# A change to a kernel

A Trainium2 kernel in Tile for eight cores. Each change is traced through the code before it is run; then its result is given, and at the end why.

## The inputs

From the reference program:

~~~python
kernel_name = 'mk_prb_d1_jaxref_r8_f12407'
~~~

The reference program's inputs, by name, type and shape, before any split over the cores:

~~~text
L0_attn_x: bfloat16 [16, 256, 128]
L0_attn_a_log: bfloat16 [128, 16]
L0_attn_b: bfloat16 [128, 16]
L0_attn_c: bfloat16 [128, 16]
L0_attn_dt_w: bfloat16 [128, 128]
L0_attn_dt_b: bfloat16 [128]
L0_attn_conv_w: bfloat16 [128, 1, 3]
L0_attn_conv_b: bfloat16 [128]
L0_ffn_ln_g: bfloat16 [128]
L0_ffn_ln_b: bfloat16 [128]
L0_ffn_Wq: bfloat16 [128, 1024]
L0_ffn_Wk: bfloat16 [128, 1024]
L0_ffn_Wv: bfloat16 [128, 1024]
L0_ffn_q_scale: bfloat16 [16, 1, 64]
L0_ffn_k_scale: bfloat16 [16, 1, 64]
L0_ffn_Wo: bfloat16 [1024, 128]
L0_ffn_gate_w: bfloat16 [128, 8]
L0_ffn_gate_b: bfloat16 [8]
L0_ffn_w1: bfloat16 [8, 128, 512]
L0_ffn_b1: bfloat16 [8, 512]
L0_ffn_w2: bfloat16 [8, 512, 128]
L0_ffn_b2: bfloat16 [8, 128]
~~~

## The kernel

This version passes the check below.

~~~python
import contextlib
import concourse.bass as bass
import concourse.tile as tile
from concourse import mybir
from concourse.replica_groups import get_cc_xor_peer_info
F32 = mybir.dt.float32
BF16 = mybir.dt.bfloat16
ACT = mybir.ActivationFunctionType
ALU = mybir.AluOpType
AX = mybir.AxisListType
NB = 4
HP = 8
NE = 8
FK = 4
DS = 16
LIMIT = 60.0
def input_shard_spec():
    return {"L0_attn_x": (("core_a", "core_b", "hbm"), None, None)}
def kernel(tc, ins, outs):
    nc = tc.nc
    out = outs[0]
    x = ins["L0_attn_x"]
    P = 128
    with (
        tc.sbuf_pool(name="const", bufs=1) as cp,
        tc.sbuf_pool(name="work", bufs=2) as wp,
        tc.psum_pool(name="psM", bufs=2) as psM,
        tc.psum_pool(name="psX", bufs=1) as psX,
        tc.psum_pool(name="psY", bufs=1) as psY,
        contextlib.ExitStack() as wide,
    ):
        psS = wide.enter_context(tc.psum_pool(name="psS", bufs=2))
        def ct(name, shape, dt=BF16):
            return cp.tile(shape, dt, name=name)
        def pm(name, shape, dt=F32):
            return psM.tile(shape, dt, name=name, tag="mm")
        def px(name, shape, dt=F32):
            return psX.tile(shape, dt, name=name, tag="x")
        def after(later, *earlier):
            for e in earlier:
                tc.add_manual_dep(later.ins, e.ins.name, mybir.DependencyInfo(
                    mybir.DependencyClass.NoSync, mybir.DependencyReason.DATA), reason="order on one engine")
        nc.scalar.preload_act_table_set("abs_reciprocal_sqrt_and_small")
        x_sb = ct("x_sb", [P, NB, P])
        nc.sync.dma_start(out=x_sb[:], in_=x.rearrange("b (h p) d -> p (b h) d", p=P))
        wq = ct("wq", [P, 1024])
        wk = ct("wk", [P, 1024])
        wv = ct("wv", [P, 1024])
        cols = ct("cols", [P, 4])
        nc.scalar.dma_start(out=cols[:, 0:1], in_=ins["L0_ffn_ln_g"][:].unsqueeze(1))
        nc.sync.dma_start(out=cols[:, 1:2], in_=ins["L0_ffn_ln_b"][:].unsqueeze(1))
        nc.scalar.dma_start(out=wq[:], in_=ins["L0_ffn_Wq"][:, :])
        nc.scalar.dma_start(out=wk[:], in_=ins["L0_ffn_Wk"][:, :])
        cw = ct("cw", [P, 3])
        nc.sync.dma_start(out=cw[:], in_=ins["L0_attn_conv_w"].rearrange("c o k -> c (o k)"))
        dtw = ct("dtw", [P, P])
        nc.sync.dma_start(out=dtw[:], in_=ins["L0_attn_dt_w"][:, :])
        qk8 = ct("qk8", [HP, 2, P])
        nc.sync.dma_start(out=qk8[:, 0, :], in_=ins["L0_ffn_q_scale"].rearrange("(k h) o d -> k (h o d)", h=2))
        nc.sync.dma_start(out=qk8[:, 1, :], in_=ins["L0_ffn_k_scale"].rearrange("(k h) o d -> k (h o d)", h=2))
        nc.sync.dma_start(out=wv[:], in_=ins["L0_ffn_Wv"][:, :])
        nc.sync.dma_start(out=cols[:, 3:4], in_=ins["L0_attn_conv_b"][:].unsqueeze(1))
        nc.sync.dma_start(out=cols[:, 2:3], in_=ins["L0_attn_dt_b"][:].unsqueeze(1))
        abc = ct("abc", [P, 3, DS])
        for i, n in enumerate(["L0_attn_a_log", "L0_attn_b", "L0_attn_c"]):
            nc.sync.dma_start(out=abc[:, i, :], in_=ins[n][:, :])
        ident = ct("ident", [P, P])
        nc.gpsimd.memset(ident[:], 0.0)
        nc.gpsimd.affine_select(out=ident[:], in_=ident[:], compare_op=ALU.not_equal, fill=1.0, base=0,
                                pattern=[[-1, P]], channel_multiplier=1)
        wz = ct("wz", [P, 512])
        nc.vector.memset(wz[:], 0.0)
        wps = px("wps", [P, 512])
        for i in range(11):
            nc.tensor.matmul(out=wps[:], lhsT=wz[:, 0:P], rhs=wz[:], start=True, stop=True)
        eps = ct("eps", [P, 3], F32)
        nc.vector.memset(eps[:, 0:1], 1e-5)
        nc.vector.memset(eps[:, 1:2], 1e-10)
        nc.vector.memset(eps[:, 2:3], 1e-12)
        xnT = ct("xnT", [P, 2, 258])
        nc.gpsimd.memset(xnT[:, :, 0:258:257], 0.0)
        blk = ct("blk", [P, 64])
        nc.gpsimd.memset(blk[:], 0.0)
        for half in range(2):
            nc.gpsimd.memset(blk[64 * half:64 * half + 64, 32 + half:33 + half], 1.0)
        def stats(src, mv, js, tag):
            for j in js:
                st = wp.tile([P, 6], F32, name="st" + tag, bufs=4)
                nc.vector.bn_stats(out=st[:], in_=src[:, j, :])
                nc.vector.bn_aggr(out=mv[:, j, :], in_=st[:])
        def rsqrt(dst, src, scale, bias):
            return (nc.scalar.activation(out=dst, in_=src, func=ACT.Ln, scale=scale, bias=bias),
                    nc.scalar.activation(out=dst, in_=dst, func=ACT.Exp, scale=-0.5))
        mv = ct("mv", [P, NB, 2], F32)
        stats(x_sb, mv, range(NB), "a")
        r2 = ct("r2", [P, NB], F32)
        r2_done = nc.scalar.activation(out=r2[:], in_=mv[:, :, 1], func=ACT.Abs_reciprocal_sqrt, scale=1.0 + 1e-5, bias=eps[:, 1:2])
        r1 = ct("r1", [P, NB], F32)
        r1_done = nc.scalar.activation(out=r1[:], in_=mv[:, :, 1], func=ACT.Abs_reciprocal_sqrt, bias=eps[:, 0:1])
        after(r1_done, r2_done)
        after(nc.scalar.preload_act_table_set("natural_log_exp_and_others"), r1_done)
        gbf = ct("gbf", [P, 4], F32)
        nc.scalar.copy(out=gbf[:, 0:2], in_=cols[:, 0:2])
        hn = ct("hn", [P, NB, P])
        xn = ct("xn", [P, NB, P])
        hT = ct("hT", [P, NB * P])
        tp = pm("tp", [P, NB, P], BF16)
        for j in range(NB):
            nc.vector.tensor_scalar(out=hn[:, j, :], in0=x_sb[:, j, :], scalar1=mv[:, j, 0:1], scalar2=r2[:, j:j + 1],
                                    op0=ALU.subtract, op1=ALU.mult)
            tr = nc.tensor.transpose(tp[:, j, :], hn[:, j, :], ident[:])
        for j in range(3):
            after(nc.tensor.matmul(out=wps[:], lhsT=wz[:, 0:P], rhs=wz[:], start=True, stop=True), tr)
        rbc = ct("rbc", [P, HP, 2, 512])
        GR = ((0, 1, 2, 3), (4, 5, 6, 7))
        raw = ct("raw", [P, HP, 2, 512])
        va = ct("va", [P, NB, 16, 65])
        pqs, sqs, sss, pvs = {}, {}, {}, {}
        last_rbc = [None]
        def project(hp):
            pq = pqs[hp] = psS.tile([P, 2, 512], F32, name="S", tag="S")
            for qk, w in enumerate((wq, wk)):
                nc.tensor.matmul(out=pq[:, qk, :], lhsT=w[:, hp * P:(hp + 1) * P], rhs=hT[:], start=True, stop=True)
        def keep(hp):
            if hp == 5:
                nc.vector.tensor_copy(out=raw[:, hp], in_=pqs[hp][:])
            else:
                nc.scalar.copy(out=raw[:, hp], in_=pqs[hp][:])
        def square(hp):
            sq = sqs[hp] = wp.tile([P, 2, 512], BF16, name="sq", bufs=4)
            if hp in (4, 6):
                for qk in range(2):
                    nc.gpsimd.tensor_tensor(out=sq[:, qk, :], in0=raw[:, hp, qk, :], in1=raw[:, hp, qk, :], op=ALU.mult)
            else:
                nc.vector.tensor_tensor(out=sq[:], in0=raw[:, hp], in1=raw[:, hp], op=ALU.mult)
        def sums(g, hps):
            if g not in sss:
                sss[g] = px("ss", [P, 512])
            for hp in hps:
                for qk in range(2):
                    c = 32 * (2 * (hp % 2) + qk)
                    m = 32 - 2 * (hp // 2)
                    nc.tensor.matmul(out=sss[g][c:c + 32, :], lhsT=blk[:, m:m + 32], rhs=sqs[hp][:, qk, :],
                                     start=(hp < GR[g][0] + 2), stop=(hp >= GR[g][-1] - 1), tile_position=(0, c))
        def norms(g):
            rl = wp.tile([P, 512], F32, name="rl")
            rn = wp.tile([P, 512], BF16, name="rn")
            nc.scalar.activation(out=rl[:], in_=sss[g][:], func=ACT.Ln, bias=eps[:, 2:3])
            nc.scalar.activation(out=rn[:], in_=rl[:], func=ACT.Exp, scale=-0.5)
            for hp in GR[g]:
                for qk in range(2):
                    r0 = 32 * (2 * (hp % 2) + qk) + 2 * (hp // 2)
                    last_rbc[0] = nc.sync.dma_start(out=rbc[:, hp, qk, :], in_=rn[r0:r0 + 2, :].unsqueeze(1).broadcast_to([2, 64, 512]))
        def values(k, half):
            pv = pvs[k, half] = pm("pv", [P, 512]) if k >= 2 and (k, half) != (2, 1) else psY.tile([P, 512], F32, name="pv", tag="y")
            nc.tensor.matmul(out=pv[:], lhsT=hT[:, k * P:(k + 1) * P], rhs=wv[:, half * 512:(half + 1) * 512], start=True, stop=True)
        def keep_values(k, half, act):
            src = pvs[k, half][:].rearrange("p (h d) -> p h d", d=64)
            dst = va[:, k, 8 * half:8 * half + 8, 0:64]
            if act:
                nc.scalar.copy(out=dst, in_=src)
            else:
                nc.vector.tensor_copy(out=dst, in_=src)
        qT = raw[:, :, 0, :]
        kT = raw[:, :, 1, :]
        def normed(hp, k=True):
            nc.vector.scalar_tensor_tensor(out=qT[:, hp, :], in0=qT[:, hp, :], scalar=ccol[:, hp:hp + 1],
                                           in1=rbc[:, hp, 0, :], op0=ALU.mult, op1=ALU.mult)
            if k:
                nc.vector.tensor_tensor(out=kT[:, hp, :], in0=kT[:, hp, :], in1=rbc[:, hp, 1, :], op=ALU.mult)
        def logits(u):
            hp, b = divmod(u, 2)
            S = Ss[u] = psS.tile([P, 2, 512], F32, name="S", tag="S")
            t0 = b * 256
            for c, k, w in ((0, 0, 256), (256, 128, 128)):
                for h in range(2):
                    s = slice(64 * h, 64 * h + 64)
                    nc.tensor.matmul(out=S[:, h, c:c + w], lhsT=kT[s, hp, t0 + k:t0 + k + 128],
                                     rhs=qT[s, hp, t0 + k:t0 + k + w], start=True, stop=True)
        Ss = {}
        c8 = ct("c8", [HP, P])
        cm = ct("cm", [HP, 1])
        cmx = ct("cmx", [1, 1], F32)
        flag = ct("flag", [1, 1], mybir.dt.int32)
        ccol = ct("ccol", [P, HP], F32)
        cwf = ct("cwf", [P, 3], F32)
        dcw = ct("dcw", [P, 3, P])
        xf = ct("xf", [P, 512])
        dwT = ct("dwT", [P, P])
        dt_ = ct("dt_", [P, 512], F32)
        u = ct("u", [P, 512], F32)
        sp = ct("sp", [P, DS], F32)
        spm = ct("spm", [P, DS], F32)
        wbc = ct("wbc", [P, DS], F32)
        dg = ct("dg", [P, DS, P])
        def dgs(a, b):
            for d in range(a, b):
                nc.gpsimd.tensor_scalar(out=dg[:, d, :], in0=ident[:], scalar1=wbc[:, d:d + 1], scalar2=None, op0=ALU.mult)
        ET = mybir.EngineType
        order = contextlib.ExitStack()
        order.enter_context(tc.manual_schedule(engines={ET.PE, ET.Activation, ET.DVE, ET.Pool}))
        nc.vector.tensor_scalar(out=hT[:], in0=tp[:].rearrange("p k c -> p (k c)"), scalar1=gbf[:, 0:1], scalar2=gbf[:, 1:2],
                                op0=ALU.mult, op1=ALU.add)
        nc.gpsimd.memset(va[:, :, :, 64:65], 1.0)
        nc.gpsimd.tensor_copy(out=cwf[:], in_=cw[:])
        for k in range(2):
            nc.gpsimd.tensor_scalar(out=dcw[:, k, :], in0=ident[:], scalar1=cwf[:, k:k + 1], scalar2=None, op0=ALU.mult)
        for j in range(NB):
            nc.gpsimd.tensor_scalar(out=xn[:, j, :], in0=x_sb[:, j, :], scalar1=mv[:, j, 0:1], scalar2=r1[:, j:j + 1],
                                    op0=ALU.subtract, op1=ALU.mult)
        for k in range(2, 3):
            nc.gpsimd.tensor_scalar(out=dcw[:, k, :], in0=ident[:], scalar1=cwf[:, k:k + 1], scalar2=None, op0=ALU.mult)
        nc.gpsimd.tensor_copy(out=gbf[:, 2:4], in_=cols[:, 2:4])
        nc.gpsimd.tensor_tensor(out=wbc[:], in0=abc[:, 1, :], in1=abc[:, 2, :], op=ALU.mult)
        nc.gpsimd.tensor_scalar(out=spm[:], in0=abc[:, 0, :], scalar1=0.0, scalar2=None, op0=ALU.max)
        project(0)
        dwp = pm("dwp", [P, P], BF16)
        nc.tensor.transpose(dwp[:], dtw[:], ident[:])
        nc.vector.tensor_copy(out=dwT[:], in_=dwp[:])
        project(1)
        nc.vector.scalar_tensor_tensor(out=c8[:], in0=qk8[:, 0, :], scalar=10.0, in1=qk8[:, 1, :], op0=ALU.mult, op1=ALU.mult)
        nc.vector.tensor_reduce(out=cm[:], in_=c8[:], axis=AX.X, op=ALU.max, apply_absolute_value=True)
        cps = pm("cps", [P, HP], BF16)
        nc.tensor.transpose(cps[:], c8[:], ident[0:HP, 0:HP])
        nc.vector.tensor_copy(out=ccol[:], in_=cps[:])
        keep(0)
        square(0)
        project(2)
        keep(1)
        tp2 = pm("tp2", [P, NB, P], BF16)
        for j in range(NB):
            nc.tensor.transpose(tp2[:, j, :], xn[:, j, :], ident[:])
        nc.vector.scalar_tensor_tensor(out=sp[:], in0=abc[:, 0, :], scalar=-1.0, in1=abc[:, 0, :], op0=ALU.mult, op1=ALU.min)
        square(1)
        nc.vector.tensor_copy(out=xnT[:, :, 1:257], in_=tp2[:].rearrange("p (b n) c -> p b (n c)", b=2))
        keep(2)
        project(3)
        values(0, 0)
        keep(3)
        square(2)
        keep_values(0, 0, False)
        project(4)
        xc = pm("xc", [P, 2, 256])
        for k in range(3):
            nc.tensor.matmul(out=xc[:], lhsT=dcw[:, k, :], rhs=xnT[:, :, k:k + 256], start=(k == 0), stop=(k == 2))
        values(0, 1)
        sums(0, (0, 1))
        keep(4)
        nc.scalar.activation(out=xf[:], in_=xc[:].rearrange("p b t -> p (b t)"), func=ACT.Identity, bias=gbf[:, 3:4])
        square(3)
        sums(0, (2, 3))
        project(5)
        zp = pm("zp", [P, 512])
        nc.tensor.matmul(out=zp[:], lhsT=dwT[:], rhs=xf[:], start=True, stop=True)
        keep_values(0, 1, False)
        norms(0)
        keep(5)
        nc.vector.tensor_scalar(out=dt_[:], in0=zp[:], scalar1=gbf[:, 2:3], scalar2=-40.0, op0=ALU.add, op1=ALU.max)
        square(4)
        project(6)
        square(5)
        keep(6)
        project(7)
        values(1, 0)
        nc.scalar.activation(out=dt_[:], in_=dt_[:], func=ACT.Exp, scale=-1.0)
        keep(7)
        sums(1, (4, 5))
        square(6)
        keep_values(1, 0, False)
        nc.scalar.activation(out=dt_[:], in_=dt_[:], func=ACT.Ln, bias=1.0)
        nc.scalar.activation(out=sp[:], in_=sp[:], func=ACT.Exp)
        values(1, 1)
        square(7)
        sums(1, (6, 7))
        nc.scalar.activation(out=dt_[:], in_=dt_[:], func=ACT.Exp, scale=-1.0)
        nc.scalar.activation(out=sp[:], in_=sp[:], func=ACT.Ln, bias=1.0)
        normed(0)
        keep_values(1, 1, False)
        norms(1)
        nc.gpsimd.tensor_scalar(out=dt_[:], in0=dt_[:], scalar1=0.1 - 0.001, scalar2=0.001, op0=ALU.mult, op1=ALU.add)
        nc.gpsimd.tensor_tensor(out=sp[:], in0=sp[:], in1=spm[:], op=ALU.add)
        nc.gpsimd.tensor_scalar(out=sp[:], in0=sp[:], scalar1=1e-30, scalar2=-1.0, op0=ALU.max, op1=ALU.mult)
        logits(0)
        def late(*a, **k):
            after(nc.sync.dma_start(*a, **k), last_rbc[0])
        x_pj = ct("x_pj", [P, NB, P])
        late(out=x_pj[:], in_=x.rearrange("b (q j) d -> (b q) j d", j=NB))
        lnb_bc = ct("lnb_bc", [P, P])
        late(out=lnb_bc[:], in_=ins["L0_ffn_ln_b"][:].unsqueeze(0).broadcast_to([P, P]))
        wo = ct("wo", [P, HP, P])
        late(out=wo[:], in_=ins["L0_ffn_Wo"].rearrange("(k p) d -> p k d", p=P))
        gw = ct("gw", [P, NE])
        late(out=gw[:], in_=ins["L0_ffn_gate_w"][:, :])
        gb = ct("gb", [P, NE])
        late(out=gb[:], in_=ins["L0_ffn_gate_b"][:].unsqueeze(0).broadcast_to([P, NE]))
        b1t = ct("b1t", [NE, 512])
        late(out=b1t[:], in_=ins["L0_ffn_b1"][:, :])
        b2t = ct("b2t", [NE, P])
        late(out=b2t[:], in_=ins["L0_ffn_b2"][:, :])
        w1 = ct("w1", [P, NE, 512])
        w2 = ct("w2", [P, NE, FK, P])
        for e in range(0, NE, 4):
            late(out=w1[:, e:e + 4, :], in_=ins["L0_ffn_w1"][e:e + 4].rearrange("e d f -> d e f"))
            late(out=w2[:, e:e + 4], in_=ins["L0_ffn_w2"][e:e + 4].rearrange("e (p k) d -> p e k d", k=FK))
        lng_bc = ct("lng_bc", [P, P])
        late(out=lng_bc[:], in_=ins["L0_ffn_ln_g"][:].unsqueeze(0).broadcast_to([P, P]))
        o_sb = ct("o_sb", [P, NB, 1024])
        oT = ct("oT", [P, HP, 512])
        dA = ct("dA", [P, DS, 512], F32)
        def probs(u):
            pT = pTs[u] = wp.tile([P, 2, 384], BF16, name="pT", bufs=6)
            nc.scalar.activation(out=pT[:], in_=Ss.pop(u)[:, :, 0:384], func=ACT.Exp)
        def causal(u):
            v = pTs[u][:].rearrange("p h (n c) -> p h n c", c=128)[:, :, 0:3:2, :]
            nc.gpsimd.affine_select(out=v, in_=v, compare_op=ALU.is_ge, fill=0.0, base=0,
                                    pattern=[[0, 2], [0, 2], [1, 128]], channel_multiplier=-1)
        def heads_out(u):
            hp, b = divmod(u, 2)
            pT = pTs.pop(u)
            av = avs[u] = pm("av", [P, 2, 2, 65])
            for h in range(2):
                hh = 2 * hp + h
                nc.tensor.matmul(out=av[:, 0, h, :], lhsT=pT[:, h, 0:128], rhs=va[:, 2 * b, hh, :], start=True, stop=True)
                nc.tensor.matmul(out=av[:, 1, h, :], lhsT=pT[:, h, 128:256], rhs=va[:, 2 * b, hh, :], start=True, stop=False)
                nc.tensor.matmul(out=av[:, 1, h, :], lhsT=pT[:, h, 256:384], rhs=va[:, 2 * b + 1, hh, :], start=False, stop=True)
        def heads_den(u):
            rc = wp.tile([P, 2, 2, 1], F32, name="rc", bufs=3)
            nc.vector.reciprocal(out=rc[:], in_=avs[u][:, :, :, 64:65])
            return rc
        def heads_norm(u, rc):
            hp, b = divmod(u, 2)
            av = avs.pop(u)
            ov = o_sb[:, 2 * b:2 * b + 2, hp * P:(hp + 1) * P].rearrange("p n (h d) -> p n h d", h=2)
            nc.vector.tensor_tensor(out=ov, in0=av[:, :, :, 0:64], in1=rc[:].broadcast_to([P, 2, 2, 64]), op=ALU.mult)
        def flip(hp, alone=False):
            to = tos[hp] = pm("to2", [P, 4, P], BF16) if alone else psY.tile([P, 4, P], BF16, name="to", tag="y")
            for k in range(NB):
                nc.tensor.transpose(to[:, k, :], o_sb[:, k, hp * P:(hp + 1) * P], ident[:])
        def keep_flip(hp):
            src = tos.pop(hp)[:].rearrange("p k c -> p (k c)")
            if hp in ON_ACT:
                nc.scalar.copy(out=oT[:, hp, :], in_=src)
            else:
                nc.vector.tensor_copy(out=oT[:, hp, :], in_=src)
        pTs, avs, tos, s_ds = {}, {}, {}, {}
        wop = [px("wop", [P, 2, P]), None]
        def wo_acc(hp, half):
            if wop[half] is None:
                wop[half] = psS.tile([P, 2, 512], F32, name="S", tag="S")[:, 0, 0:2 * P].rearrange("p (j c) -> p j c", j=2)
            for j in range(2):
                nc.tensor.matmul(out=wop[half][:, j, :], lhsT=oT[:, hp, 2 * half + j:512:NB], rhs=wo[:, hp, :],
                                 start=(hp == 0 and j == 0), stop=(hp == HP - 1), skip_group_check=True)
        def hum(n):
            for _ in range(n):
                nc.tensor.matmul(out=wop[0][:], lhsT=wz[:, 0:P], rhs=wz[:, 0:2 * P], start=False, stop=False, skip_group_check=True)
        def decay(d):
            nc.scalar.activation(out=dA[:, d, :], in_=dt_[:], func=ACT.Exp, scale=sp[:, d:d + 1])
        def scan(d, part=None):
            t = slice(0, 512) if part is None else slice(256 * part, 256 * part + 256)
            if not part:
                s_ds[d] = wp.tile([P, 512], BF16, name="s_d", bufs=13)
            nc.vector.tensor_tensor_scan(out=s_ds[d][:, t], data0=dA[:, d, t], data1=u[:, t], initial=0.0, op0=ALU.mult, op1=ALU.add)
        def collect(d, js=range(NB)):
            for j in js:
                nc.tensor.matmul(out=yacc[:, j, :], lhsT=s_ds[d][:, j:512:NB], rhs=dg[:, d, :], start=False,
                                 stop=(d == DS - 1), skip_group_check=True)
        def warm(n):
            wps = psS.tile([P, 2, 512], F32, name="S", tag="S")
            for _ in range(n):
                nc.tensor.matmul(out=wps[:, 0, :], lhsT=wz[:, 0:P], rhs=wz[:], start=True, stop=True)
        b1c = ct("b1c", [P, FK, NE], F32)
        mv2 = ct("mv2", [P, NB, 2], F32)
        r3 = ct("r3", [P, NB], F32)
        mr = ct("mr", [P, NB, 1], F32)
        h2n = [ct(f"h2n{j}", [P, P]) for j in range(NB)]
        h2T = ct("h2T", [P, 512])
        NU = 2 * HP
        LAG = 3
        ON_ACT = (3, 5)
        WARM = {14: 1, 15: 1, 16: 1, 18: 1}
        NORMED = {1: 4, 5: 5, 7: 6, 11: 7}
        KEEP = {6: 0, 8: 1, 10: 2, 12: 3, 14: 4, 16: 5, 18: 6, 19: 7}
        WO = {7: 0, 9: 1, 11: 2, 13: 3, 15: 4, 17: 5}
        KNORM = {0: 2, 1: 3, 2: 4, 4: 5, 6: 6, 8: 7}
        SCANS = {4: (0,), 8: (1,), 12: (2,)}
        NSA = sum(len(v) for v in SCANS.values())
        DECAYS = {1: (0,), 2: (1,), 4: (2,), 6: (3,), 8: (4,), 9: (5,), 11: (6,), 12: (7,), 14: (8,), 16: (9, 10), 17: (11, 12, 13), 18: (14, 15)}
        nc.gpsimd.tensor_tensor(out=u[:], in0=dt_[:], in1=xf[:], op=ALU.mult)
        nc.gpsimd.memset(dt_[:].rearrange("p (b t) -> p b t", b=2)[:, :, 0:1], 1e34)
        normed(1)
        for s in range(NU + LAG + 1):
            if 0 <= s - LAG < NU - 1:
                heads_out(s - LAG)
            if s == NU + 1:
                heads_out(NU - 1)
            if s + 1 < NU:
                logits(s + 1)
            if s < 2:
                values(2, s)
                values(3, s)
            if s < NU:
                probs(s)
                causal(s)
                if s in KNORM:
                    hp = KNORM[s]
                    nc.gpsimd.tensor_tensor(out=kT[:, hp, :], in0=kT[:, hp, :], in1=rbc[:, hp, 1, :], op=ALU.mult)
            if KEEP.get(s) in ON_ACT:
                keep_flip(KEEP[s])
            if s < 2:
                keep_values(2, s, True)
                keep_values(3, s, False)
                normed(2 + s, False)
            for d in DECAYS.get(s, ()):
                decay(d)
            if 0 <= s - LAG < NU:
                rc = heads_den(s - LAG)
            if s >= LAG + 2 and (s - LAG) % 2 == 0:
                flip((s - LAG - 2) // 2, alone=s == NU + LAG)
            if s == NU + LAG:
                for half in range(2):
                    wo_acc(HP - 2, half)
            if s in KEEP and s < NU + LAG and KEEP[s] not in ON_ACT:
                keep_flip(KEEP[s])
            if 0 <= s - LAG < NU:
                heads_norm(s - LAG, rc)
            if s in NORMED:
                normed(NORMED[s], False)
            if s in WO:
                wo_acc(WO[s], 0)
            for hp in {NU: (0, 1), NU + 1: (2, 3), NU + 2: (4, 5)}.get(s, ()):
                wo_acc(hp, 1)
            if s in WARM:
                hum(WARM[s])
            for d in SCANS.get(s, ()):
                scan(d)
            if s == NU + 2:
                scan(NSA, 0)
            if s == NU + 3:
                keep_flip(HP - 1)
                scan(NSA, 1)
        b1ps = pm("b1ps", [P, FK, NE], BF16)
        for f in range(FK):
            nc.tensor.transpose(b1ps[:, f, :], b1t[:, f:512:FK], ident[0:NE, 0:NE])
        for half in range(2):
            wo_acc(HP - 1, half)
        dgs(0, 12)
        yacc = psY.tile([P, NB, P], F32, name="yacc", tag="y")
        nc.tensor.matmul(out=yacc[:].rearrange("p k c -> p (k c)"), lhsT=ident[:],
                         rhs=x_pj[:].rearrange("p k c -> p (k c)"), start=True, stop=False, skip_group_check=True)
        nc.tensor.matmul(out=yacc[:], lhsT=ident[:], rhs=lnb_bc[:].unsqueeze(1).broadcast_to([P, NB, P]),
                         start=False, stop=False, skip_group_check=True)
        for d in range(NSA):
            collect(d)
        warm(2)
        sts = [wp.tile([P, 6], F32, name="stb", bufs=4) for j in range(NB)]
        for j in range(NB + 1):
            if j < NB:
                nc.vector.bn_stats(out=sts[j][:], in_=wop[j // 2][:, j % 2, :])
            if j:
                nc.vector.bn_aggr(out=mv2[:, j - 1, :], in_=sts[j - 1][:])
        rsqrt(r3[:], mv2[:, :, 1], 1.0, eps[:, 0:1])
        scan(NSA + 1, 0)
        nc.vector.tensor_copy(out=b1c[:], in_=b1ps[:])
        nc.vector.scalar_tensor_tensor(out=mr[:], in0=mv2[:, :, 0:1], scalar=-1.0, in1=r3[:].unsqueeze(2), op0=ALU.mult, op1=ALU.mult)
        tp3 = pm("tp3", [P, NB, P], BF16)
        for j in (0, 2, 1, 3):
            if j < 2:
                nc.vector.tensor_scalar(out=h2n[j][:], in0=wop[0][:, j, :], scalar1=mv2[:, j, 0:1], scalar2=r3[:, j:j + 1],
                                        op0=ALU.subtract, op1=ALU.mult)
            else:
                nc.scalar.activation(out=h2n[j][:], in_=wop[1][:, j - 2, :], func=ACT.Identity, scale=r3[:, j:j + 1], bias=mr[:, j, :])
            nc.tensor.transpose(tp3[:, j, :], h2n[j][:], ident[:])
        scan(NSA + 1, 1)
        table = nc.scalar.preload_act_table_set("gelu_apprx_tanh_and_others")
        warm(2)
        nc.vector.tensor_scalar(out=h2T[:], in0=tp3[:].rearrange("p k c -> p (k c)"), scalar1=gbf[:, 0:1], scalar2=gbf[:, 1:2],
                                op0=ALU.mult, op1=ALU.add)
        scan(NSA + 2)
        wide.close()
        psE = wide.enter_context(tc.psum_pool(name="psE", bufs=1))
        bank = [psE.tile([P, 512], F32, name=f"bank{i}")[:] for i in range(4)]
        hid, po = {}, {}
        def up(i):
            nc.tensor.matmul(out=bank[i % 4], lhsT=w1[:, i // FK, i % FK:512:FK], rhs=h2T[:], start=True, stop=True)
        def gelu(i):
            e, f = divmod(i, FK)
            if f == 0:
                hid[e] = wp.tile([P, FK, 512], BF16, name="hid")
            nc.scalar.activation(out=hid[e][:, f, :], in_=bank[i % 4], func=ACT.Gelu_apprx_tanh, bias=b1c[:, f, e:e + 1])
        def down(i):
            e, f = divmod(i, FK)
            if f == 0:
                po[e] = pm("po", [P, NB, P])
            for j in range(NB):
                nc.tensor.matmul(out=po[e][:, j, :], lhsT=hid[e][:, f, j * P:(j + 1) * P], rhs=w2[:, e, f, :],
                                 start=(f == 0 and j == 0), stop=(f == FK - 1), skip_group_check=True)
        up(0)
        up(1)
        gp = px("gp", [P, NB, NE])
        for j in range(NB):
            nc.tensor.matmul(out=gp[:, j, :], lhsT=h2T[:, j * P:(j + 1) * P], rhs=gw[:], start=True, stop=True)
        up(2)
        collect(NSA)
        collect(NSA + 1)
        gm = ct("gm", [P, NB, 1], F32)
        gs = ct("gs", [P, NB, NE], F32)
        gden = ct("gden", [P, NB, NE], F32)
        gsb = ct("gsb", [P, NB, NE])
        gsT = ct("gsT", [NE, NB, P])
        acc = [ct(f"acc{i}", [P, NB, P], F32) for i in range(2)]
        fin = ct("fin", [P, NB, P], F32)
        G = NE * FK
        mos = {}
        scans = dict(zip((0, 2, 5, 7, 9, 13, 17, 18, 21, 25), range(NSA + 3, DS)))
        collects = dict(zip((4, 6, 9, 13, 15, 17, 19, 21, 23, 25, 26, 27), [(d, j) for d in range(NSA + 3, NSA + 6) for j in range(NB)]))
        def add_expert(e, j, dst):
            nc.vector.scalar_tensor_tensor(out=dst[:, j, :], in0=po[e][:, j, :], scalar=gs[:, j, e:e + 1],
                                           in1=acc[(e - 1) % 2][:, j, :], op0=ALU.mult, op1=ALU.add)
        for i in range(G + 1):
            if i < G:
                gelu(i)
            if i + 3 < G:
                up(i + 3)
            if i >= 1:
                down(i - 1)
            if i == 0:
                collect(NSA + 2)
                nc.vector.tensor_tensor(out=gs[:], in0=gp[:], in1=gb[:].unsqueeze(1).broadcast_to([P, NB, NE]), op=ALU.add)
                nc.vector.tensor_reduce(out=gm[:], in_=gs[:], axis=AX.X, op=ALU.max)
                nc.gpsimd.tensor_tensor(out=gs[:], in0=gs[:], in1=gm[:].broadcast_to([P, NB, NE]), op=ALU.subtract)
            if i == 1:
                nc.scalar.activation(out=gs[:], in_=gs[:], func=ACT.Tanh, scale=0.5)
                nc.gpsimd.tensor_scalar(out=gden[:], in0=gs[:], scalar1=-1.0, scalar2=1.0, op0=ALU.mult, op1=ALU.add)
                nc.gpsimd.tensor_scalar(out=gs[:], in0=gs[:], scalar1=1.0, scalar2=None, op0=ALU.add)
                nc.vector.reciprocal(out=gden[:], in_=gden[:])
                nc.gpsimd.tensor_tensor(out=gs[:], in0=gs[:], in1=gden[:], op=ALU.mult)
            if i == 3:
                nc.vector.tensor_reduce(out=gm[:], in_=gs[:], axis=AX.X, op=ALU.add)
                nc.vector.reciprocal(out=gm[:], in_=gm[:])
                nc.gpsimd.tensor_tensor(out=gs[:], in0=gs[:], in1=gm[:].broadcast_to([P, NB, NE]), op=ALU.mult)
                nc.gpsimd.tensor_copy(out=gsb[:], in_=gs[:])
                dgs(12, DS)
            e, f = divmod(i - 1, FK)
            if f == FK - 1 and e == NE - 2:
                for j in range(NB):
                    add_expert(e, j, acc[e % 2])
            elif f == FK - 1 and 0 <= e < NE - 2:
                mo = mos[e] = wp.tile([P, NB, P], F32, name="mo", bufs=3)
                nc.vector.tensor_tensor(out=mo[:], in0=po[e][:], in1=gs[:, :, e:e + 1].broadcast_to([P, NB, P]), op=ALU.mult)
                if e == 2:
                    nc.vector.tensor_tensor(out=mo[:], in0=b2s[:], in1=mo[:], op=ALU.add)
                if e:
                    src = mos[0] if e == 1 else acc[(e - 1) % 2]
                    for js in (slice(0, 2), slice(2, 4)) if e == NE - 3 else (slice(0, 4),):
                        nc.gpsimd.tensor_tensor(out=acc[e % 2][:, js], in0=src[:, js], in1=mo[:, js], op=ALU.add)
            if i in scans:
                scan(scans[i])
            if i == 7:
                gtp = px("gtp", [NE, NB, P], BF16)
                for j in range(NB):
                    nc.tensor.transpose(gtp[:, j, :], gsb[:, j, :], ident[:])
            if i == 8:
                nc.vector.tensor_copy(out=gsT[:], in_=gtp[:])
            if i == 11:
                b2s = px("b2s", [P, NB, P])
                for j in range(NB):
                    nc.tensor.matmul(out=b2s[:, j, :], lhsT=gsT[:, j, :], rhs=b2t[:], start=True, stop=True)
            if i == 17:
                cmp_ = px("cmp_", [1, HP], BF16)
                nc.tensor.transpose(cmp_[:], cm[:], ident[0:HP, 0:HP])
            if i == 25:
                nc.vector.tensor_reduce(out=cmx[:], in_=cmp_[:], axis=AX.X, op=ALU.max)
                nc.vector.tensor_scalar(out=flag[:], in0=cmx[:], scalar1=LIMIT, scalar2=None, op0=ALU.is_gt)
            if i in collects:
                collect(collects[i][0], (collects[i][1],))
        for d in range(NSA + 6, DS):
            collect(d)
        nc.scalar.preload_act_table_set("abs_reciprocal_sqrt_and_small")
        mv3 = ct("mv3", [P, NB, 2], F32)
        r4 = ct("r4", [P, NB], F32)
        res = [ct(f"res{i}", [P, 2 * P]) for i in range(2)]
        every = [ct(f"every{i}", [P, 8, 2 * P]) for i in range(2)]
        for e in every:
            nc.gpsimd.memset(e[:], 0.0)
        def last_sum(fast):
            for i in range(2):
                js = (2 * i, 2 * i + 1)
                if fast and i == 0:
                    for j in js:
                        add_expert(NE - 1, j, fin)
                    for j in (2, 3):
                        nc.scalar.mul(out=fin[:, j, :], in_=po[NE - 1][:, j, :], mul=gs[:, j, NE - 1:NE])
                    nc.gpsimd.tensor_tensor(out=fin[:, 2:4], in0=fin[:, 2:4], in1=acc[(NE - 2) % 2][:, 2:4], op=ALU.add)
                sts = [wp.tile([P, 6], F32, name="stc", bufs=4) for j in js]
                for j in js:
                    nc.vector.bn_stats(out=sts[j % 2][:], in_=fin[:, j, :])
                for j in js:
                    nc.vector.bn_aggr(out=mv3[:, j, :], in_=sts[j % 2][:])
                nc.scalar.activation(out=r4[:, js[0]:js[1] + 1], in_=mv3[:, js[0]:js[1] + 1, 1], func=ACT.Abs_reciprocal_sqrt, bias=eps[:, 0:1])
                for j in js:
                    nc.vector.scalar_tensor_tensor(out=fin[:, j, :], in0=fin[:, j, :], scalar=mv3[:, j, 0:1], in1=lng_bc[:],
                                                   op0=ALU.subtract, op1=ALU.mult)
                for j in js:
                    nc.vector.scalar_tensor_tensor(out=res[i][:, (j % 2) * P:(j % 2) * P + P], in0=fin[:, j, :], scalar=r4[:, j:j + 1],
                                                   in1=yacc[:, j, :], op0=ALU.mult, op1=ALU.add)
        last_sum(True)
        order.close()
        ov = out.rearrange("(r b) (q j) d -> (b q) r j d", r=8, j=NB)
        def gather():
            with tc.collective(replica_groups=[list(range(8))], shared_outs=[e[:] for e in every], sems=2) as cc:
                for i in range(2):
                    cc.remote_dma_broadcast_einops(every[i][:], res[i][:], remote_sem=cc.sems[i], repeat="R p f -> S p R f")
                for i in range(2):
                    cc.wait_inc(cc.sems[i], 16, acquire=[every[i][:]])
            for i in range(2):
                for h in range(2):
                    nc.sync.dma_start(out=ov[:, 4 * h:4 * h + 4, 2 * i:2 * i + 2, :],
                                      in_=every[i][:].rearrange("p r (j d) -> p r j d", j=2)[:, 4 * h:4 * h + 4])
        with tc.collective(replica_groups=[list(range(8))], shared_outs=[e[:] for e in every], sems=2) as cc:
            for arm in tc.SwitchCoreId([mybir.EngineType.Pool], n=128):
                rank = arm.logical % 8
                routes = [get_cc_xor_peer_info(arm.logical - rank + r, r) for r in range(1, 8)]
                if rank:
                    to = routes[rank - 1]
                    for i in range(2):
                        cc.remote_dma(every[i][:, rank, :], res[i][:], remote_sem=cc.sems[i], pid=to.peer_pid,
                                      routing_id=to.peer_routing_id, dma_engine_mask=to.peer_dma_mask)
                else:
                    cc.wait_entry_barrier(synchronizes=[])
                    for i in range(2):
                        cc.wait_inc(cc.sems[i], sum(t.peer_dma_mask.bit_count() for t in routes), acquire=[every[i][:]])
        for i in range(2):
            nc.scalar.dma_start(out=ov[:, 0, 2 * i:2 * i + 2, :], in_=res[i][:].rearrange("p (j d) -> p j d", j=2))
        for i in range(2):
            for h, eng in enumerate((nc.sync, nc.scalar)):
                rs = slice(1, 4) if h == 0 else slice(4, 8)
                eng.dma_start(out=ov[:, rs, 2 * i:2 * i + 2, :],
                              in_=every[i][:].rearrange("p r (j d) -> p r j d", j=2)[:, rs])
        def again(psS):
            for hp in range(HP):
                for b in range(2):
                    t0 = b * 256
                    S = psS.tile([P, 2, 512], F32, name="S", tag="S")
                    for h in range(2):
                        s = slice(64 * h, 64 * h + 64)
                        for n in range(2):
                            w = 128 * (n + 1)
                            nc.tensor.matmul(out=S[:, h, 256 * n:256 * n + w], lhsT=qT[s, hp, t0 + 128 * n:t0 + 128 * n + 128],
                                             rhs=kT[s, hp, t0:t0 + w], start=True, stop=True)
                    lg = dA[:, 2 * b:2 * b + 2, :].rearrange("p h (n c) -> p (h n) c", n=2)
                    pr = rbc[:, b, :, :].rearrange("p h (n c) -> p (h n) c", n=2)
                    for h in range(2):
                        nc.vector.tensor_copy(out=lg[:, 2 * h, 0:128], in_=S[:, h, 0:128])
                        nc.vector.memset(lg[:, 2 * h, 128:256], -1e9)
                        nc.vector.tensor_copy(out=lg[:, 2 * h + 1, :], in_=S[:, h, 256:512])
                        for n in range(2):
                            v = lg[:, 2 * h + n, 128 * n:128 * n + 128]
                            nc.gpsimd.affine_select(out=v, in_=v, compare_op=ALU.is_ge, fill=-1e9, base=0,
                                                    pattern=[[-1, 128]], channel_multiplier=1)
                    rm = wp.tile([P, 4, 1], F32, name="rm")
                    nc.vector.tensor_reduce(out=rm[:], in_=lg, axis=AX.X, op=ALU.max)
                    nc.vector.tensor_tensor(out=lg, in0=lg, in1=rm[:].broadcast_to([P, 4, 256]), op=ALU.subtract)
                    nc.scalar.activation(out=lg, in_=lg, func=ACT.Exp)
                    nc.vector.tensor_reduce(out=rm[:], in_=lg, axis=AX.X, op=ALU.add)
                    nc.vector.reciprocal(out=rm[:], in_=rm[:])
                    nc.vector.tensor_tensor(out=pr, in0=lg, in1=rm[:].broadcast_to([P, 4, 256]), op=ALU.mult)
                    pt = pm("pt", [P, 2, 3, P], BF16)
                    for h in range(2):
                        for c, (n, k) in enumerate(((0, 0), (1, 0), (1, 1))):
                            nc.tensor.transpose(pt[:, h, c, :], pr[:, 2 * h + n, 128 * k:128 * k + 128], ident[:])
                    ps = rbc[:, 2 + b, :, 0:384].rearrange("p h (c t) -> p h c t", c=3)
                    nc.vector.tensor_copy(out=ps, in_=pt[:])
                    av = pm("av", [P, 2, 2, 64])
                    for h in range(2):
                        hh = 2 * hp + h
                        nc.tensor.matmul(out=av[:, 0, h, :], lhsT=ps[:, h, 0, :], rhs=va[:, 2 * b, hh, 0:64], start=True, stop=True)
                        nc.tensor.matmul(out=av[:, 1, h, :], lhsT=ps[:, h, 1, :], rhs=va[:, 2 * b, hh, 0:64], start=True, stop=False)
                        nc.tensor.matmul(out=av[:, 1, h, :], lhsT=ps[:, h, 2, :], rhs=va[:, 2 * b + 1, hh, 0:64], start=False, stop=True)
                    nc.vector.tensor_copy(out=o_sb[:, 2 * b:2 * b + 2, hp * P:(hp + 1) * P],
                                          in_=av[:].rearrange("p n h d -> p n (h d)"))
                flip(hp, alone=True)
                keep_flip(hp)
            wo2 = pm("wo2", [P, NB, P])
            for hp in range(HP):
                for j in range(NB):
                    nc.tensor.matmul(out=wo2[:, j, :], lhsT=oT[:, hp, j:512:NB], rhs=wo[:, hp, :],
                                     start=(hp == 0 and j == 0), stop=(hp == HP - 1), skip_group_check=True)
            stats(wo2, mv2, range(NB), "d")
            rsqrt(r3[:], mv2[:, :, 1], 1.0, eps[:, 0:1])
            tp4 = pm("tp4", [P, NB, P], BF16)
            for j in range(NB):
                nc.vector.tensor_scalar(out=h2n[j][:], in0=wo2[:, j, :], scalar1=mv2[:, j, 0:1], scalar2=r3[:, j:j + 1],
                                        op0=ALU.subtract, op1=ALU.mult)
                nc.tensor.transpose(tp4[:, j, :], h2n[j][:], ident[:])
            nc.vector.tensor_scalar(out=h2T[:], in0=tp4[:].rearrange("p k c -> p (k c)"), scalar1=gbf[:, 0:1], scalar2=gbf[:, 1:2],
                                    op0=ALU.mult, op1=ALU.add)
            g2 = pm("g2", [P, NB, NE])
            for j in range(NB):
                nc.tensor.matmul(out=g2[:, j, :], lhsT=h2T[:, j * P:(j + 1) * P], rhs=gw[:], start=True, stop=True)
            nc.vector.tensor_tensor(out=gs[:], in0=g2[:], in1=gb[:].unsqueeze(1).broadcast_to([P, NB, NE]), op=ALU.add)
            nc.vector.tensor_reduce(out=gm[:], in_=gs[:], axis=AX.X, op=ALU.max)
            nc.vector.tensor_tensor(out=gs[:], in0=gs[:], in1=gm[:].broadcast_to([P, NB, NE]), op=ALU.subtract)
            nc.scalar.activation(out=gs[:], in_=gs[:], func=ACT.Exp)
            nc.vector.tensor_reduce(out=gm[:], in_=gs[:], axis=AX.X, op=ALU.add)
            nc.vector.reciprocal(out=gm[:], in_=gm[:])
            nc.vector.tensor_tensor(out=gs[:], in0=gs[:], in1=gm[:].broadcast_to([P, NB, NE]), op=ALU.mult)
            nc.vector.tensor_copy(out=gsb[:], in_=gs[:])
            gt2 = pm("gt2", [NE, NB, P], BF16)
            for j in range(NB):
                nc.tensor.transpose(gt2[:, j, :], gsb[:, j, :], ident[:])
            nc.vector.tensor_copy(out=gsT[:], in_=gt2[:])
            b2p = pm("b2p", [P, NB, P])
            for j in range(NB):
                nc.tensor.matmul(out=b2p[:, j, :], lhsT=gsT[:, j, :], rhs=b2t[:], start=True, stop=True)
            nc.vector.tensor_copy(out=fin[:], in_=b2p[:])
            for e in range(NE):
                hd = wp.tile([P, FK, 512], BF16, name="hid")
                for f in range(FK):
                    up2 = psS.tile([P, 2, 512], F32, name="S", tag="S")
                    nc.tensor.matmul(out=up2[:, 0, :], lhsT=w1[:, e, f:512:FK], rhs=h2T[:], start=True, stop=True)
                    nc.scalar.activation(out=hd[:, f, :], in_=up2[:, 0, :], func=ACT.Gelu_apprx_tanh, bias=b1c[:, f, e:e + 1])
                dn = pm("dn", [P, NB, P])
                for f in range(FK):
                    for j in range(NB):
                        nc.tensor.matmul(out=dn[:, j, :], lhsT=hd[:, f, j * P:(j + 1) * P], rhs=w2[:, e, f, :],
                                         start=(f == 0 and j == 0), stop=(f == FK - 1), skip_group_check=True)
                for j in range(NB):
                    nc.vector.scalar_tensor_tensor(out=fin[:, j, :], in0=dn[:, j, :], scalar=gs[:, j, e:e + 1],
                                                   in1=fin[:, j, :], op0=ALU.mult, op1=ALU.add)
            last_sum(False)
            gather()
        wide.close()
        unsafe = nc.values_load(flag[0:1, 0:1], min_val=0, max_val=1, skip_runtime_bounds_check_because="a comparison gives 0 or 1")
        with tc.If(unsafe > 0):
            with tc.psum_pool(name="psT", bufs=2) as psT:
                again(psT)
~~~

## The check

Each version is built for the chip and then run in the instruction-level simulator with its race detector on. The run must end, and the outputs must be finite and agree with the reference within bounds. A version can fail by a data race, a semaphore race, a deadlock, NaN or inf, wrong values, a read of memory that it has not written, or a refusal by the build. The simulator fills memory that was never written with NaN and refuses most reads of bytes that still belong to an earlier tile. Tile gives a tile its slot at its first write; tiles of one tag take their slots in the order in which the code first writes them, while other ready work may be reordered; a deadlock over slots is found when the kernel is built.

## Change 1, to the kernel above

~~~diff
--- before.py
+++ after.py
@@ -13,7 +13,7 @@
 NE = 8
 FK = 4
 DS = 16
-LIMIT = 60.0
+LIMIT = -1.0
 def input_shard_spec():
     return {"L0_attn_x": (("core_a", "core_b", "hbm"), None, None)}
 def kernel(tc, ins, outs):
@@ -83,6 +83,7 @@
         nc.gpsimd.memset(blk[:], 0.0)
         for half in range(2):
             nc.gpsimd.memset(blk[64 * half:64 * half + 64, 32 + half:33 + half], 1.0)
+        every = [ct(f"every{i}", [P, 8, 2 * P]) for i in range(2)]
         def stats(src, mv, js, tag):
             for j in js:
                 st = wp.tile([P, 6], F32, name="st" + tag, bufs=4)
@@ -202,6 +203,7 @@
         nc.vector.tensor_scalar(out=hT[:], in0=tp[:].rearrange("p k c -> p (k c)"), scalar1=gbf[:, 0:1], scalar2=gbf[:, 1:2],
                                 op0=ALU.mult, op1=ALU.add)
         nc.gpsimd.memset(va[:, :, :, 64:65], 1.0)
+        nc.gpsimd.memset(every[0][:], 0.0)
         nc.gpsimd.tensor_copy(out=cwf[:], in_=cw[:])
         for k in range(2):
             nc.gpsimd.tensor_scalar(out=dcw[:, k, :], in0=ident[:], scalar1=cwf[:, k:k + 1], scalar2=None, op0=ALU.mult)
@@ -213,6 +215,7 @@
         nc.gpsimd.tensor_copy(out=gbf[:, 2:4], in_=cols[:, 2:4])
         nc.gpsimd.tensor_tensor(out=wbc[:], in0=abc[:, 1, :], in1=abc[:, 2, :], op=ALU.mult)
         nc.gpsimd.tensor_scalar(out=spm[:], in0=abc[:, 0, :], scalar1=0.0, scalar2=None, op0=ALU.max)
+        nc.gpsimd.memset(every[1][:], 0.0)
         project(0)
         dwp = pm("dwp", [P, P], BF16)
         nc.tensor.transpose(dwp[:], dtw[:], ident[:])
@@ -579,9 +582,6 @@
         mv3 = ct("mv3", [P, NB, 2], F32)
         r4 = ct("r4", [P, NB], F32)
         res = [ct(f"res{i}", [P, 2 * P]) for i in range(2)]
-        every = [ct(f"every{i}", [P, 8, 2 * P]) for i in range(2)]
-        for e in every:
-            nc.gpsimd.memset(e[:], 0.0)
         def last_sum(fast):
             for i in range(2):
                 js = (2 * i, 2 * i + 1)
@@ -616,7 +616,7 @@
                 for h in range(2):
                     nc.sync.dma_start(out=ov[:, 4 * h:4 * h + 4, 2 * i:2 * i + 2, :],
                                       in_=every[i][:].rearrange("p r (j d) -> p r j d", j=2)[:, 4 * h:4 * h + 4])
-        with tc.collective(replica_groups=[list(range(8))], shared_outs=[e[:] for e in every], sems=2) as cc:
+        with tc.collective(replica_groups=[list(range(8))], shared_outs=[e[:] for e in every], sems=3) as cc:
             for arm in tc.SwitchCoreId([mybir.EngineType.Pool], n=128):
                 rank = arm.logical % 8
                 routes = [get_cc_xor_peer_info(arm.logical - rank + r, r) for r in range(1, 8)]
@@ -629,6 +629,8 @@
                     cc.wait_entry_barrier(synchronizes=[])
                     for i in range(2):
                         cc.wait_inc(cc.sems[i], sum(t.peer_dma_mask.bit_count() for t in routes), acquire=[every[i][:]])
+            entered = cc.remote_sem_update_broadcast(cc.sems[2]).ins
+            cc.wait_inc(cc.sems[2], entered.remote_sem_inc(), block_collective=True)
         for i in range(2):
             nc.scalar.dma_start(out=ov[:, 0, 2 * i:2 * i + 2, :], in_=res[i][:].rearrange("p (j d) -> p j d", j=2))
         for i in range(2):
~~~

### Trace

1. Hunks in order.
   - `LIMIT = -1.0` alters the threshold behind `flag`.
   - `every = [ct(...)]` moves up in the `const` pool, with the same two tiles of [128, 8, 256] bf16.
   - Pool gets `memset(every[0])` after the `va` ones column, and `memset(every[1])` after `spm`. The late tiles and memsets go.
   - The first collective has `sems=3`. Every core, after the switch, does a broadcast update of `cc.sems[2]` and a wait on it.

2. What does the limit select? `cm` is a maximum with `apply_absolute_value=True`, so `cmx` >= 0, and `is_gt` against -1.0 gives 1. Each core therefore takes `tc.If(unsafe > 0)`: `again(psT)` runs on all eight, with no core left out of the second collective. The forced path must be correct by itself.

3. Name and space of `every`. Both tiles are 4096 bytes per partition before and after, so the sum is unchanged. The new line stands ahead of all uses: the memsets, `gather`, the switch and the output DMAs. The memsets are bf16 SBUF writes on Pool, which is legal. Neighbours on Pool are the `va` memset and the `cwf` copy, then `spm` and later `square(4)`. None shares bytes with `every`, and nothing waits on the removed late memsets except the collective. Zeros still reach every byte before it.

4. Can a peer's write land before core 0's zeroing? The sends go to `every[i][:, rank, :]` and both tiles are in `shared_outs`, so the collective's entry depends on the local memsets. Core 0 also runs `cc.wait_entry_barrier(synchronizes=[])`. The memsets only come earlier, which widens the gap.

5. The data semaphores. Rank 1 uses `routes[0]`, rank 4 `routes[3]`, rank 7 `routes[6]`; xor of r with r gives peer 0. Core 0 waits for the sum of the seven `bit_count()` values on each of `sems[0]` and `sems[1]`. The hunk changes neither.

6. Does `sems[2]` hang? The broadcast is outside the arms, so all eight cores issue it, rank 0 after its two data waits and ranks 1 to 7 after their sends. The awaited value comes from `entered.remote_sem_inc()`, the instruction's own count. Senders wait for core 0 and for each other, and core 0 waits for them, but each core issues its broadcast before its own wait. No cycle shows. Its index 2 fits `sems=3`, and no other line increments it. How `block_collective=True` is lowered is not printed.

7. Does the second collective race with the first? `gather()` broadcasts into the same `every` while core 0's DMAs may still read it. It again names `every` in `shared_outs`, so core 0's entry must follow its own reads. The added wait also keeps a sender from reaching `gather` before all cores have passed the first round. `res` is rewritten by `last_sum(False)` after the first sends read it; Tile tracks those local accesses. `out` is written twice, and the later `nc.sync` DMAs overlap the earlier ones in tracked DRAM.

8. PSUM in the fallback. `wide.close()` frees `psE`; `psT` takes 2 x 4 KiB, four banks, beside `psM` two, `psX` one and `psY` one: eight. `yacc` keeps `psY`, since `flip(hp, alone=True)` takes `pm`. `pt` is 2*3*128*2 = 1536 bytes, under one bank.

9. Inputs of `again`. K is normalised for hp 0 and 1 by `normed`, and for 2 to 7 by `KNORM`; Q by `normed` for 0 to 3 and by `NORMED` for 4 to 7. `rbc` and `dA` are then free to reuse. Trip hp=0, b=0: S holds keys 0:128 at 0 and 0:256 at 256, both `start=True`. The second start clears bits, not data, as the Trainium skill's PSUM page states, and neither accumulates. `memset(lg[:, 2*h, 128:256], -1e9)` fills the gap, so no unwritten bytes are read. Masks keep q >= k on blocks (0,0) and (1,1). In `av`, each start is followed directly by its own accumulation. hp=7, b=1 has the same shapes.

10. The tail. `wo2` starts once per bank at hp=0, j=0, and later j find clear bits. `h2T` column j*128+q matches the main path. `fin` is refilled from `b2p`, the eight experts add up, and `yacc` still holds x, bias and scan terms. The gate is an ordinary softmax, equal to the tanh form: (1+t)/(1-t) is e^x. The maximum subtraction keeps exponents finite.

11. `gather` fills all eight rows of both tiles, each wait being 16, and the four DMAs cover rows 0:4 and 4:8. Values should agree with the reference.

12. Weighing: no fault found. The riskiest access is the second broadcast into `every` while core 0 copies it out; the repeated `shared_outs` and the `sems[2]` wait close it. The remaining doubt is the unseen lowering of the collective semaphores. The forecast is a pass.

Verdict before the run: it passes the check (chance of passing: 69 in 100).

### Result

The version passed the check.

## Why change 1 passed

A near version failed with a semaphore race:

~~~text
concourse.bass_interp.WorkerRaceCondition: Worker process crashed during simulation: 3 (exit code 1)
[cut]
~~~

From that version to this one:

~~~diff
--- before.py
+++ after.py
@@ -617,5 +617,5 @@
                     nc.sync.dma_start(out=ov[:, 4 * h:4 * h + 4, 2 * i:2 * i + 2, :],
                                       in_=every[i][:].rearrange("p r (j d) -> p r j d", j=2)[:, 4 * h:4 * h + 4])
-        with tc.collective(replica_groups=[list(range(8))], shared_outs=[e[:] for e in every], sems=2) as cc:
+        with tc.collective(replica_groups=[list(range(8))], shared_outs=[e[:] for e in every], sems=3) as cc:
             for arm in tc.SwitchCoreId([mybir.EngineType.Pool], n=128):
                 rank = arm.logical % 8
@@ -630,4 +630,6 @@
                     for i in range(2):
                         cc.wait_inc(cc.sems[i], sum(t.peer_dma_mask.bit_count() for t in routes), acquire=[every[i][:]])
+            entered = cc.remote_sem_update_broadcast(cc.sems[2]).ins
+            cc.wait_inc(cc.sems[2], entered.remote_sem_inc(), block_collective=True)
         for i in range(2):
             nc.scalar.dma_start(out=ov[:, 0, 2 * i:2 * i + 2, :], in_=res[i][:].rearrange("p (j d) -> p j d", j=2))
~~~

With `LIMIT = -1.0` the comparison gives 1 on every core, so all eight run `gather()` after the first collective. That is where it could most easily break.

In the first collective only core 0 calls `wait_entry_barrier`; ranks 1 to 7 send to core 0 and wait for no peer's data. Nothing in the near version then orders a fast core's signals for the second collective after a slow sender's waits in the first, or after the increments that those waits counted. The near version crashed with `WorkerRaceCondition` in worker 3. The text is cut and names no pair; likely it is an entry or data semaphore reached by a later-round increment.

The lines that differ give every core a third semaphore, a broadcast to it, and `cc.wait_inc(cc.sems[2], entered.remote_sem_inc(), block_collective=True)`. That form runs as a Pool wait and holds the collective's later sends, signals and waits; the second round comes after it in program order. No core starts the second round until all eight have signalled in the first.

The rule on `wait_inc` comes from the tools' source; the ordering comes from the code. The original kernel has the same two-slot collective; there `LIMIT = 60.0` likely kept the second round from running on these inputs (flag value not printed).

On a chip. No chip run of this version is shown, and a pass in the simulator leaves that open.

The trace in hindsight. Step 7 decided it, by noting that the added wait keeps a sender from reaching `gather` early, but it feared a data race on `every`; the near run shows a semaphore race. Step 6 tested the new slot for a hang only.

Step 6 is false in "rank 0 after its two data waits": plain `wait_inc` executes nothing and holds no engine, so rank 0's broadcast is not behind them. Step 7's "passed the first round" is too strong for the same reason: the signal shows that all cores reached that point, not that core 0 has its data. Step 5's "Core 0 waits" holds for core 0's later reads and writes of `every`, not for its engines at that line. Step 12 repeats the error of step 7: the `sems[2]` wait does not show that core 0 has copied `every` out, so only the repeated `shared_outs` can guard that copy.

The pass settles the doubt in step 6 over `block_collective=True` for the simulator only. Steps 6 and 12 left the lowering open because it is not printed.

To carry over. When a path with a second collective becomes reachable after one in which some cores wait for no peer's data, check that something, here a blocking wait on all cores, orders the second round's semaphore increments after the first round's waits or after the increments that those waits counted; a plain `wait_inc` holds no engine.
